# A change to a kernel

A Trainium2 kernel in Tile for eight cores. Each change is traced through the code before it is run; then its result is given, and at the end why.

## The inputs

From the reference program:

~~~python
kernel_name = 'mk_decoder_preln_d1_seqx_r4_a5c9f9'
~~~

The reference program's inputs, by name, type and shape, before any split over the cores:

~~~text
x: bfloat16 [16, 256, 256]
ctx_1024: bfloat16 [16, 256, 256]
L0_attn_w_qkv: bfloat16 [256, 768]
L0_attn_w_out: bfloat16 [256, 256]
L0_attn_b_out: bfloat16 [256]
L0_xattn_ln_media_w: bfloat16 [256]
L0_xattn_ln_media_b: bfloat16 [256]
L0_xattn_ln_lat_w: bfloat16 [256]
L0_xattn_ln_lat_b: bfloat16 [256]
L0_xattn_Wq: bfloat16 [256, 512]
L0_xattn_Wk: bfloat16 [256, 512]
L0_xattn_Wv: bfloat16 [256, 512]
L0_xattn_Wout: bfloat16 [512, 256]
L0_ffn_Wm: bfloat16 [256, 256]
L0_ffn_bm: bfloat16 [256]
L0_ffn_expert_emb: bfloat16 [32, 16]
L0_ffn_W1: bfloat16 [16, 32, 128]
L0_ffn_b1: bfloat16 [16, 128]
L0_ffn_W2: bfloat16 [16, 128, 32]
L0_ffn_b2: bfloat16 [16, 32]
L0_ffn_Wo: bfloat16 [256, 256]
L0_ffn_bo: bfloat16 [256]
~~~

## The kernel

This version passes the check below. Parts that the changes do not touch are left out, as marked.

~~~python
import contextlib
import itertools
import numpy as np
from concourse import bass, mybir
from concourse.kernels.custom_comms.operand import DstId, remote_transfer
from concourse.libnrt import (
    TRN2_NUM_CORES_PER_NODE as NODE,
    PhysicalAddress,
    get_dma_mask_from_physical,
    logical_to_physical_core_id,
)
BF = mybir.dt.bfloat16
F32 = mybir.dt.float32
ALU = mybir.AluOpType
ACTF = mybir.ActivationFunctionType
AX = mybir.AxisListType
EPS = 1e-5
RMAX = 1.0e18
RMIN = 1.0e-18
BIG = 1.0e9
def input_shard_spec():
    sh = (("core_a", "core_b", "hbm"), None, None)
    return {"x": sh, "ctx_1024": sh}
# ... lines 24 to 58 left out
def kernel(tc, ins, outs):
# ... lines 60 to 64 left out
    with contextlib.ExitStack() as es:
        pool = lambda n, b, **k: es.enter_context(tc.tile_pool(name=n, bufs=b, **k))
# ... lines 67 to 71 left out
        def ps(g, shape, dt=F32):
            t = mmp.tile([128, 512], F32, name=f"mm{g}", tag=f"mm{g}")
            ap = t[:]
            if dt == BF:
                ap = ap.bitcast(BF)
            n = int(np.prod(shape[1:]))
            ap = ap[:, 0:n]
            if len(shape) == 3:
                ap = ap.rearrange("p (a b) -> p a b", a=shape[1])
            elif len(shape) == 4:
                ap = ap.rearrange("p (a b c) -> p a b c", a=shape[1], b=shape[2])
            return ap
        HM = 12
        def ring(pat, **k):
            return wp.tile([128, 1024], BF, name="hm", tag="hm", bufs=HM)[:].rearrange(pat, **k)
        def bg():
            return big.tile([128, 2, 512], F32, name="bgt", tag="bgt")
        def mm(out, l, r, start=True, stop=True):
            nc.tensor.matmul(out, l, r, start=start, stop=stop)
        def wload(name, src, shape, q=None):
            t = cp.tile(shape, BF, name=name)
            (q or nc.sync).dma_start(out=t[:], in_=src)
            return t
        cf = cp.tile([128, 88], F32, name="cf")
        rt = cp.tile([128, 2, 256], F32, name="rt")
        x_sb = [wload("x0", ins["x"][0].rearrange("(p j) d -> p j d", j=2), [128, 2, 256])]
        nc.scalar.dma_start(out=cf[:], in_=cf_d[:])
        wqkv = cp.tile([128, 2, 768], BF, name="wqkv")
# ... lines 100 to 105 left out
        nhalf = cp.tile([128, 2], F32, name="nhalf")
        nc.gpsimd.memset(nhalf[:], -0.5)
        warm = cp.tile([128, 2], F32, name="warm")
        nc.scalar.activation(warm[:], nhalf[:], ACTF.Exp)
        zero = cp.tile([128, 512], BF, name="zero")
        nc.vector.memset(zero[:].bitcast(F32), 0.0)
        vec = cp.tile([128, 128], BF, name="vec")
# ... lines 113 to 123 left out
        sa = cp.tile([128, 536], F32, name="sa")
        selA = sa[:, 0:512].bitcast(BF).rearrange("p (h m) -> p h m", h=8)
        selG = sa[:, 524:536].bitcast(BF)
        w1 = cp.tile([128, 2, 16, 128], BF, name="w1")
        w1m = cp.tile([128, 6, 128], BF, name="w1m")
        w2 = cp.tile([128, 6, 3, 32], BF, name="w2")
        b1r = cp.tile([128, 128], BF, name="b1r")
        embD = cp.tile([128, 64], BF, name="embD")
        b2bd = cp.tile([128, 2, 128], BF, name="b2bd")
        def load_ffn():
            for t in (embD[:], b2bd[:].rearrange("p c o -> p (c o)"), w1m[:].rearrange("p b i -> p (b i)")):
                nc.gpsimd.memset(t.bitcast(F32), 0.0)
            nc.gpsimd.memset(w2[:, 4:6, 2, :], 0.0)
            for a in range(4):
                nc.sync.dma_start(out=embD[32 * a:32 * a + 32, 16 * a:16 * a + 16], in_=ins["L0_ffn_expert_emb"][:, :])
            for a in range(2):
                nc.sync.dma_start(out=w1[32 * a:32 * a + 32, a], in_=ins["L0_ffn_W1"].rearrange("e d i -> d e i"))
            for a in range(3):
                n = min(6, 16 - 6 * a)
                nc.sync.dma_start(out=w2[:, 0:n, a, :], in_=ins["L0_ffn_W2"][6 * a:6 * a + n].rearrange("b i o -> i b o"))
            nc.sync.dma_start(out=sa[:], in_=sa_d[:])
            nc.sync.dma_start(out=b1r[96:112], in_=ins["L0_ffn_b1"][:, :])
            for a in range(3):
                n = min(6, 16 - 6 * a)
                nc.sync.dma_start(out=w1m[32 * a:32 * a + 32, 0:n], in_=ins["L0_ffn_W1"][6 * a:6 * a + n].rearrange("b d i -> d b i"))
            for h in range(8):
                nc.sync.dma_start(out=b2bd[16 * h:16 * h + 16, h // 4, 32 * (h % 4):32 * (h % 4) + 32], in_=ins["L0_ffn_b2"][:, :])
            nc.sync.dma_start(out=bo[:], in_=ins["L0_ffn_bo"][:].partition_broadcast(128))
        wo = cp.tile([128, 2, 256], BF, name="wo")
        bo = cp.tile([128, 256], BF, name="bo")
        va_ = [cp.tile([128, 2, 16, 17], BF, name=f"va{b}") for b in range(2)]
        xv_ = [cp.tile([128, 4, 8, 65], BF, name=f"xv{b}") for b in range(2)]
        RC = cp.tile([128, 2, 2, 24], F32, name="RC")
        ones = cp.tile([128, 1], BF, name="ones")
        ones_r = cp.tile([1, 128], BF, name="ones_r")
        vecT = cp.tile([128, 26], F32, name="vecT")
        b2T = cp.tile([128, 2, 128], BF, name="b2T")
        b2wo = cp.tile([128, 256], BF, name="b2wo")
# ... lines 162 to 164 left out
        def setup_x():
            pv = ps(0, [128, 128], BF)
            nc.tensor.transpose(pv, vec[:], ident)
            nc.vector.tensor_copy(vecT[:], pv[:, 0:26])
        def setup_ffn():
            nc.sync.dma_start(out=wo[:], in_=ins["L0_ffn_Wo"].rearrange("(c p) n -> p c n", p=128))
            for b in range(6):
                nc.gpsimd.tensor_scalar(w1m[96:112, b, :], b1r[96:112], sa[96:112, 512 + b:513 + b], sa[96:112, 518 + b:519 + b], op0=ALU.mult, op1=ALU.add)
        def setup_b2():
            pb = ps(1, [128, 2, 128], BF)
            for c in range(2):
                nc.tensor.transpose(pb[:, c], b2bd[:, c], ident)
            nc.vector.tensor_copy(b2T[:], pb)
            pw = ps(1, [128, 256])
            for c in range(2):
                mm(pw, b2T[:, c], wo[:, c, :], c == 0, c == 1)
            nc.vector.tensor_copy(b2wo[:], pw)
        def set_ones():
            for v in va_:
                nc.gpsimd.memset(v[:, :, :, 16:17], 1.0)
            for v in xv_:
                nc.gpsimd.memset(v[:, :, :, 64:65], 1.0)
            nc.gpsimd.memset(ones[:], 1.0)
            nc.gpsimd.memset(ones_r[:], 1.0)
        gs = cp.tile([24, 512], BF, name="gs")
        gd = nc.dram_tensor("groups", [24, 512], BF, kind="Internal")
        od = nc.dram_tensor("onehots", [96, 512], BF, kind="Internal")
        hmask = [ring("p (h t) -> p h t", h=4) for _ in range(2)]
        def set_hmask():
            for h in range(8):
                nc.gpsimd.tensor_copy(hmask[h // 4][:, h % 4], cf[:, 80 + h:81 + h].to_broadcast([128, 256]))
        def warm_up(n):
            t = ps(1, [128, 512])
            for _ in range(n):
                mm(t, zero[:, 0:128], zero[:])
        def stats(src, j, mv):
            st = wp.tile([128, 6], F32, name="st", tag="st", bufs=16)
            nc.vector.bn_stats(st[:], src)
            nc.vector.bn_aggr(mv[:, j, :], st[:])
        def ln_factor(mv, tag, double=False):
            ve = wp.tile([128, 2], F32, name="ve", tag="ve" + tag)
            nc.vector.tensor_scalar(ve[:], mv[:, :, 1], 1.0 + EPS if double else 1.0, EPS * EPS if double else EPS, op0=ALU.mult, op1=ALU.add)
            rs = wp.tile([128, 2], F32, name="rs", tag="rs" + tag)
            nc.gpsimd.tensor_tensor(rs[:], ve[:], nhalf[:, 0:2], op=ALU.pow)
            return mv, rs
        def ln_stats(src, tag, factor=True):
            mv = wp.tile([128, 2, 2], F32, name="mv", tag="mv" + tag)
            for j in range(2):
                stats(src[:, j, :], j, mv)
            return ln_factor(mv, tag) if factor else mv
        def ln_apply(b, src, st):
            mv, rs = st
            xn = wp.tile([128, 2, 256], BF, name="xn", tag="xn", bufs=6)
            for j in range(2):
                nc.vector.tensor_scalar(xn[:, j, :], src[:, j, :], mv[:, j, 0:1], rs[:, j:j + 1], op0=ALU.subtract, op1=ALU.mult)
            pt = ps(b, [128, 2, 256], BF)
            for c in range(2):
                for j in range(2):
                    nc.tensor.transpose(pt[:, c, 128 * j:128 * j + 128], xn[:, j, 128 * c:128 * c + 128], ident)
            return pt
        def run(*gens):
            for g in gens:
                for _ in g:
                    pass
        S = [dict() for _ in range(2)]
        def attn_norm(b):
            pt = ln_apply(b, x_sb[b][:], S[b]["st"])
            xnT = wp.tile([128, 2, 256], BF, name="xnT", tag="xnT")
            nc.scalar.copy(xnT[:], pt)
            S[b].update(xnT=xnT, qk=cp.tile([128, 2, 2, 256], BF, name=f"qk{b}"), qT=cp.tile([128, 2, 8, 256], BF, name=f"qT{b}"))
        def attn_qk(b, c2):
            xnT = S[b]["xnT"]
            if (b, c2) == (0, 0):
                t = bg()
                parts = [(slice(0, 2), t[:])]
                outs_ = [t[:, i] for i in range(2)]
            else:
                parts = [(slice(i, i + 1), ps(b, [128, 1, 512])) for i in range(2)]
                outs_ = [p[1][:, 0] for p in parts]
            for i, t in enumerate(outs_):
                o = 256 * i + 128 * c2
                for c in range(2):
                    mm(t[:, 0:256], wqkv[:, c, o:o + 128], xnT[:, c, :], c == 0, c == 1)
                for c in range(2):
                    mm(t[:, 256:512], wr[:, c, o:o + 128], xnT[:, c, :], c == 0, c == 1)
                S[b]["qkp", c2] = parts
                yield
        def attn_rope(b, c2):
            qk, qT = S[b]["qk"], S[b]["qT"]
            t1 = wp.tile([128, 2, 256], BF, name="t1", tag="t1")
            t2 = wp.tile([128, 2, 256], BF, name="t2", tag="t2")
            for sl, t in S[b]["qkp", c2]:
                n = sl.stop - sl.start
                nc.vector.tensor_tensor(t1[:, sl], t[:, :, 0:256], rt[:, 0].unsqueeze(1).to_broadcast([128, n, 256]), op=ALU.mult)
                nc.vector.tensor_tensor(t2[:, sl], t[:, :, 256:512], rt[:, 1].unsqueeze(1).to_broadcast([128, n, 256]), op=ALU.mult)
            nc.vector.tensor_tensor(qk[:, c2], t1[:], t2[:], op=ALU.add)
            for i in range(2):
                nc.vector.tensor_tensor(qT[:, c2, 4 * i:4 * i + 4], qk[:, c2, 0].unsqueeze(1).to_broadcast([128, 4, 256]), hmask[i], op=ALU.mult)
        def attn_v(b):
            xnT = S[b]["xnT"]
            pvv = ps(b, [128, 2, 256])
            for j in range(2):
                for c in range(2):
                    mm(pvv[:, j], xnT[:, c, 128 * j:128 * j + 128], wqkv[:, c, 512:768], c == 0, c == 1)
            (nc.scalar.copy if b else nc.vector.tensor_copy)(va_[b][:, :, :, 0:16], pvv.rearrange("p j (h d) -> p j h d", d=16))
        def new_P():
            return wp.tile([128, 8192], BF, name="P", tag="P")
        def attn_scores(b):
            P = S[b]["P"] = new_P()
            qT, kT = S[b]["qT"], S[b]["qk"]
            for c in range(2):
                for r2 in range(2):
                    for kt in range(2):
                        t = bg()
                        for ri in range(2):
                            h = 4 * r2 + 2 * ri
                            mm(t[:, ri, :], kT[:, c, 1, 128 * kt:128 * kt + 128], qT[:, c, h:h + 2].rearrange("p h t -> p (h t)"))
                        o = 4096 * kt + 2048 * c + 1024 * r2
                        nc.scalar.activation(P[:, o:o + 1024], t[:].rearrange("p r q -> p (r q)"), ACTF.Exp, scale=0.25)
                        yield
        def safe_block(b, s_ps, n, scale, dsts):
            nm = wp.tile([128, 1], F32, name="snm", tag="snm")
            nc.vector.tensor_reduce(nm[:], s_ps, axis=AX.X, op=ALU.max, negate=True)
            nc.vector.tensor_scalar(nm[:], nm[:], scale, None, op0=ALU.mult)
            e = wp.tile([128, 512], BF, name="sex", tag="sex", bufs=1)
            nc.scalar.activation(e[:, 0:n], s_ps, ACTF.Exp, bias=nm[:], scale=scale)
            pt = ps(b, [128, n], BF)
            for k in range(n // 128):
                nc.tensor.transpose(pt[:, 128 * k:128 * k + 128], e[:, 128 * k:128 * k + 128], ident)
            nc.vector.tensor_copy(dsts, pt.rearrange("p (k q) -> p k q", q=128))
        def attn_scores_safe(b):
            P = S[b]["P"] = new_P()
            qT, kT = S[b]["qT"], S[b]["qk"]
            Pv = P[:].rearrange("p (k h q) -> p k h q", k=2, h=16)
            for j in range(2):
                for h in range(16):
                    c = h // 8
                    sp = ps(b, [128, 256])
                    mm(sp, qT[:, c, h % 8, 128 * j:128 * j + 128], kT[:, c, 1, :])
                    safe_block(b, sp, 256, 0.25, Pv[:, :, h, 128 * j:128 * j + 128])
        def attn_out(b):
            s = S[b]
            va = va_[b]
            Pv = s["P"][:].rearrange("p (k h q) -> p k h q", k=2, h=16)
            x1 = s["x1"] = rp.tile([128, 2, 256], F32, name="x1", tag="x1")
            os_, oTs = [], []
            for j in range(2):
                po = ps(b, [128, 16, 17])
                for c in range(2):
                    for h in range(8 * c, 8 * c + 8):
                        for kt in range(2):
                            mm(po[:, h, :], Pv[:, kt, h, 128 * j:128 * j + 128], va[:, kt, h, :], kt == 0, kt == 1)
                    if c == 0:
                        yield
                rc = RC[:, b, j, 0:16]
                nc.vector.reciprocal(rc, po[:, :, 16])
                o = wp.tile([128, 16, 16], BF, name="o", tag=f"o{b}")
                nc.vector.tensor_tensor(o[:], po[:, :, 0:16], rc.unsqueeze(2).to_broadcast([128, 16, 16]), op=ALU.mult)
                os_.append(o)
                yield
            for j in range(2):
                pt2 = ps(b, [128, 2, 128], BF)
                for c in range(2):
                    nc.tensor.transpose(pt2[:, c, :], os_[j][:].rearrange("p h d -> p (h d)")[:, 128 * c:128 * c + 128], ident)
                oT = wp.tile([128, 2, 128], BF, name="oT", tag=f"oT{b}")
                nc.vector.tensor_copy(oT[:], pt2)
                oTs.append(oT)
                yield
            mv = s["zmv"] = wp.tile([128, 2, 2], F32, name="mv", tag="mvz")
            for j in range(2):
                py = ps(b, [128, 256])
                mm(py, ones_r[:], bout[:], True, False)
                for c in range(2):
                    mm(py, oTs[j][:, c, :], wout[:, c, :], False, c == 1)
                nc.vector.tensor_tensor(x1[:, j, :], py, x_sb[b][:, j, :], op=ALU.add)
                stats(x1[:, j, :], j, mv)
                yield
        def x_ctx(b, g):
            kv, xk, xv = S[b]["kv"], S[b]["xk"], S[b]["xv"]
            pt = ln_apply(g, c_sb[b][:], S[b]["cst"])
            yield
            for c in range(2):
                nc.vector.tensor_scalar(kv[:, c, 0:256], pt[:, c, :], vecT[:, 0 + c:1 + c], vecT[:, 2 + c:3 + c], op0=ALU.mult, op1=ALU.add)
            yield
            t = bg()
            tk = t[:].rearrange("p a (m t) -> p (a m) t", m=2)
            for m in range(4):
                for c in range(2):
                    mm(tk[:, m], wk[:, c, 128 * m:128 * m + 128], kv[:, c, 0:256], c == 0, c == 1)
            nc.scalar.copy(xk[:, :, 0:256], tk)
            yield
            t = bg()
            for kt in range(2):
                for c in range(2):
                    mm(t[:, kt], kv[:, c, 128 * kt:128 * kt + 128], wv[:, c, :], c == 0, c == 1)
            nc.scalar.copy(xv[:, 0:2, :, 0:64], t[:].rearrange("p k (h d) -> p k h d", d=64))
        def x_k(b, half, m2, g=None, act=False):
            kv, xk = S[b]["kv"], S[b]["xk"]
            pk = ps(b if g is None else g, [128, 2, 256])
            for mi in range(2):
                m = 2 * m2 + mi
                for c in range(2):
                    mm(pk[:, mi, :], wk[:, c, 128 * m:128 * m + 128], kv[:, c, 256 * half:256 * half + 256], c == 0, c == 1)
            (nc.scalar.copy if act else nc.vector.tensor_copy)(xk[:, 2 * m2:2 * m2 + 2, 256 * half:256 * half + 256], pk)
        def x_v(b, half, g=None, act=False):
            kv, xv = S[b]["kv"], S[b]["xv"]
            for k2 in range(2):
                kt = 2 * half + k2
                pvv = ps(b if g is None else g, [128, 512])
                for c in range(2):
                    mm(pvv, kv[:, c, 128 * kt:128 * kt + 128], wv[:, c, :], c == 0, c == 1)
                (nc.scalar.copy if act else nc.vector.tensor_copy)(xv[:, kt, :, 0:64], pvv.rearrange("p (h d) -> p h d", d=64))
                yield
        def x_norm(b):
            s = S[b]
            st = ln_factor(s["zmv"], "z", True)
            yield
            pt = ln_apply(b, s["x1"][:], st)
            yield
            for c in range(2):
                nc.vector.tensor_scalar(s["kv"][:, c, 256:512], pt[:, c, :], vecT[:, 4 + c:5 + c], vecT[:, 6 + c:7 + c], op0=ALU.mult, op1=ALU.add)
            s["xq"] = ring("p (m t) -> p m t", m=4)
            yield
        def x_q(b, m2):
            kv, xq = S[b]["kv"], S[b]["xq"]
            pk = ps(b, [128, 2, 256])
            for mi in range(2):
                m = 2 * m2 + mi
                for c in range(2):
                    mm(pk[:, mi, :], wq[:, c, 128 * m:128 * m + 128], kv[:, c, 256:512], c == 0, c == 1)
            (nc.scalar.copy if b == m2 == 0 else nc.vector.tensor_copy)(xq[:, 2 * m2:2 * m2 + 2, :], pk)
        def x_scores(b, k2, m2):
            s = S[b]
            xk, xq = s["xk"], s["xq"]
            Pv = s["P"][:].rearrange("p (h k q) -> p h k q", h=8, k=4)
            for c in (2 * m2, 2 * m2 + 1):
                t = bg()
                for ki in range(2):
                    kt = 2 * k2 + ki
                    for r in range(2):
                        mm(t[:, r, 256 * ki:256 * ki + 256], xk[64 * r:64 * r + 64, c, 128 * kt:128 * kt + 128], xq[64 * r:64 * r + 64, c, :])
                nc.scalar.activation(Pv[:, 2 * c:2 * c + 2, 2 * k2:2 * k2 + 2, :].rearrange("p r k q -> p r (k q)"), t[:], ACTF.Exp, scale=0.125)
                yield
        def x_scores_safe(b):
            s = S[b]
            xk, xq = s["xk"], s["xq"]
            Pv = s["P"][:].rearrange("p (h k q) -> p h k q", h=8, k=4)
            for j in range(2):
                for h in range(8):
                    rows = slice(64 * (h % 2), 64 * (h % 2) + 64)
                    sp = ps(b, [128, 512])
                    mm(sp, xq[rows, h // 2, 128 * j:128 * j + 128], xk[rows, h // 2, :])
                    safe_block(b, sp, 512, 0.125, Pv[:, h, :, 128 * j:128 * j + 128])
        def x_out(b):
            s = S[b]
            xv, x1 = s["xv"], s["x1"]
            Pv = s["P"][:].rearrange("p (h k q) -> p h k q", h=8, k=4)
            x2 = s["x2"]
            o2 = [wp.tile([128, 8, 64], BF, name="xo", tag=f"xo{b}") for _ in range(2)]
            for hh in range(2):
                for j in range(2):
                    po = ps(b, [128, 4, 65])
                    for h4 in range(4):
                        h = 4 * hh + h4
                        for kt in range(4):
                            mm(po[:, h4, :], Pv[:, h, kt, 128 * j:128 * j + 128], xv[:, kt, h, :], kt == 0, kt == 3)
                        if h4 == 1:
                            yield
                    rc = RC[:, b, j, 16 + 4 * hh:20 + 4 * hh]
                    nc.vector.reciprocal(rc, po[:, :, 64])
                    nc.vector.tensor_tensor(o2[j][:, 4 * hh:4 * hh + 4, :], po[:, :, 0:64], rc.unsqueeze(2).to_broadcast([128, 4, 64]), op=ALU.mult)
                    yield
            oTs = []
            for j in range(2):
                pt2 = ps(b, [128, 4, 128], BF)
                for c in range(4):
                    nc.tensor.transpose(pt2[:, c, :], o2[j][:].rearrange("p h d -> p (h d)")[:, 128 * c:128 * c + 128], ident)
                oT = wp.tile([128, 4, 128], BF, name="xoT", tag=f"xoT{b}")
                nc.vector.tensor_copy(oT[:], pt2)
                oTs.append(oT)
                yield
            mv = s["fmv"] = wp.tile([128, 2, 2], F32, name="mv", tag="mvf")
            for j in range(2):
                py = ps(b, [128, 256])
                for c in range(4):
                    mm(py, oTs[j][:, c, :], wo2[:, c, :], c == 0, c == 3)
                nc.vector.tensor_tensor(x2[:, j, :], py, x1[:, j, :], op=ALU.add)
                stats(x2[:, j, :], j, mv)
                yield
        def bad_flag():
            rcf = RC[:].rearrange("p b j h -> p (b j h)")
            fx = wp.tile([128, 2], F32, name="fmx", tag="fmx")
            nc.vector.tensor_reduce(fx[:, 0:1], rcf, axis=AX.X, op=ALU.max)
            nc.vector.tensor_reduce(fx[:, 1:2], rcf, axis=AX.X, op=ALU.min)
            g1 = wp.tile([128, 1], F32, name="fg1", tag="fg1")
            nc.vector.tensor_scalar(g1[:], fx[:, 0:1], RMAX, None, op0=ALU.is_le)
            nc.vector.scalar_tensor_tensor(good[:], fx[:, 1:2].to_broadcast([128, 32]), RMIN, g1[:].to_broadcast([128, 32]), op0=ALU.is_ge, op1=ALU.mult)
            with tc.collective(replica_groups=[list(range(8))], shared_outs=[goods[:]], sems=1) as cc:
                inc = cc.remote_dma_broadcast_einops(goods[:], good[:], remote_sem=cc.sems[0], repeat="R p f -> S p R f")
                cc.wait_inc(cc.sems[0], inc, acquire=[goods[:]])
        def bad_sum():
            pf = ps(0, [128, 256])
            mm(pf[0:1, :], ones[:], goods[:].rearrange("p r f -> p (r f)"))
            ft = wp.tile([1, 1], F32, name="fft", tag="fft")
            nc.vector.tensor_reduce(ft[:], pf[0:1, :], axis=AX.X, op=ALU.add)
            nc.vector.tensor_scalar(fl[:], ft[:], 128.0 * 256 - 0.5, None, op0=ALU.is_lt)
        def rexp(x, tmp):
            nc.scalar.activation(x, x, ACTF.Tanh, scale=0.5)
            nc.vector.tensor_scalar(tmp, x, -1.0, 1.0, op0=ALU.mult, op1=ALU.add)
            nc.vector.reciprocal(tmp, tmp)
            nc.vector.scalar_tensor_tensor(x, x, 1.0, tmp, op0=ALU.add, op1=ALU.mult)
        def ffn_pre(b):
            s = S[b]
            st = ln_factor(s["fmv"], "f")
            yield
            pt = ln_apply(b, s["x2"][:], st)
            fT = wp.tile([128, 2, 256], BF, name="fT", tag="fT")
            nc.vector.tensor_copy(fT[:], pt)
            yield
            ph = ps(b, [128, 2, 256])
            for c2 in range(2):
                for c in range(2):
                    mm(ph[:, c2], wm[:, c, 128 * c2:128 * c2 + 128], fT[:, c, :], c == 0, c == 1)
            for c2 in range(2):
                nc.vector.tensor_scalar(s["hT"][:, c2, :], ph[:, c2], vecT[:, 8 + c2:9 + c2], None, op0=ALU.add)
            yield
        def new_R(bs):
            R = new_P()
            for i, b in enumerate(bs):
                S[b]["t4"] = R[:, 4096 * i:4096 * i + 2048].rearrange("p (h t) -> p h t", h=8)
                S[b]["ohT"] = R[:, 4096 * i + 2048:4096 * i + 2816].rearrange("p (k t) -> p k t", k=3)
                nc.gpsimd.memset(R[96:128, 4096 * i:4096 * i + 2048].bitcast(F32), float(np.array([0x3F803F80], np.uint32).view(np.float32)[0]))
        def ffn_route(b):
            s = S[b]
            hT, t4 = s["hT"], s["t4"]
            pl = ps(1, [128, 16, 16])
            for j in range(2):
                for c in range(2):
                    mm(pl[:, 8 * j + 4 * c:8 * j + 4 * c + 4, :].rearrange("p h e -> p (h e)"), hT[:, c, 128 * j:128 * j + 128], embD[:])
            t4v = t4.rearrange("p (c hp) t -> p hp c t", c=2)
            for hp in range(2 if b == 0 else 0, 4):
                for a in range(3):
                    nc.sync.dma_start(out=t4v[32 * a:32 * a + 32, hp], in_=hT[32 * hp:32 * hp + 32])
            B3 = [128, 16, 16]
            f32 = lambda n, shape: wp.tile(shape, F32, name=n, tag=n, bufs=1)
            L, Lm, E = (f32(n, B3) for n in ("L", "Lm", "E"))
            N, D, tp, tq = (f32(n, [128, 16, 8]) for n in ("N", "D", "tp", "tq"))
            mx, w, d, sm = f32("mx", [128, 2, 16]), f32("w", [128, 2, 16]), f32("d12", [128, 16]), f32("sm", [128, 16])
            U, W = (wp.tile([128, 2, 16, 16], BF, name=n, tag=n, bufs=1) for n in "UW")
            wide = lambda a: a.unsqueeze(2).to_broadcast(B3)
            nc.vector.tensor_tensor(L[:], pl, cf[:, 64:80].unsqueeze(1).to_broadcast(B3), op=ALU.add)
            nc.vector.tensor_reduce(mx[:, 0], L[:], axis=AX.X, op=ALU.max)
            nc.gpsimd.tensor_tensor(E[:], L[:], wide(mx[:, 0]), op=ALU.subtract)
            nc.vector.tensor_tensor(U[:, 0], L[:], wide(mx[:, 0]), op=ALU.is_equal)
            nc.vector.scalar_tensor_tensor(Lm[:], U[:, 0], -3.0e38, L[:], op0=ALU.mult, op1=ALU.add)
            nc.vector.tensor_reduce(mx[:, 1], Lm[:], axis=AX.X, op=ALU.max)
            nc.vector.tensor_tensor(d[:], mx[:, 1], mx[:, 0], op=ALU.subtract)
            nc.vector.tensor_tensor(U[:, 1], Lm[:], wide(mx[:, 1]), op=ALU.is_equal)
            s["U"] = U
            yield
            nc.scalar.activation(E[:], E[:], ACTF.Tanh, scale=0.5)
            g = nc.vector
            g.tensor_tensor(tp[:], E[:, :, 0:8], E[:, :, 8:16], op=ALU.mult)
            g.tensor_tensor(tq[:], E[:, :, 0:8], E[:, :, 8:16], op=ALU.add)
            g.tensor_scalar(N[:], tp[:], -1.0, 1.0, op0=ALU.mult, op1=ALU.add)
            g.scalar_tensor_tensor(D[:], tp[:], 1.0, tq[:], op0=ALU.add, op1=ALU.subtract)
            for m in (4, 2, 1):
                lo, hi = slice(0, m), slice(m, 2 * m)
                g.tensor_tensor(tp[:, :, lo], N[:, :, lo], D[:, :, hi], op=ALU.mult)
                g.tensor_tensor(tq[:, :, lo], N[:, :, hi], D[:, :, lo], op=ALU.mult)
                g.tensor_tensor(N[:, :, lo], tp[:, :, lo], tq[:, :, lo], op=ALU.add)
                g.tensor_tensor(D[:, :, lo], D[:, :, lo], D[:, :, hi], op=ALU.mult)
            rexp(d[:], w[:, 1])
            nc.vector.reciprocal(sm[:], N[:, :, 0])
            nc.vector.scalar_tensor_tensor(w[:, 0], D[:, :, 0], 0.5, sm[:], op0=ALU.mult, op1=ALU.mult)
            nc.vector.tensor_tensor(w[:, 1], w[:, 0], d[:], op=ALU.mult)
            for k in range(2):
                nc.vector.tensor_tensor(W[:, k], U[:, k], wide(w[:, k]), op=ALU.mult)
            nc.vector.tensor_tensor(s["wd"][:], W[:, 0], W[:, 1], op=ALU.add)
            Ww = W[:].rearrange("p k h e -> p (k h) e")
            nc.vector.tensor_reduce(s["wa"][:, :, 0:2], Ww[:, :, 0:12].rearrange("p h (a b) -> p h a b", b=6), axis=AX.X, op=ALU.add)
            nc.vector.tensor_reduce(s["wa"][:, :, 2], Ww[:, :, 12:16], axis=AX.X, op=ALU.add)
            yield
        def ffn_turn(b):
            U, ohT = S[b]["U"], S[b]["ohT"]
            pu = ps(1, [128, 2, 256], BF)
            for k in range(2):
                for j in range(2):
                    nc.tensor.transpose(pu[:, k, 128 * j:128 * j + 128], U[:, k, 8 * j:8 * j + 8].rearrange("p h e -> p (h e)"), ident)
            nc.vector.tensor_copy(ohT[:, 0:2], pu)
        def ffn_turn_w(b):
            wd, ohT = S[b]["wd"], S[b]["ohT"]
            pu = ps(1, [128, 256], BF)
            for j in range(2):
                nc.tensor.transpose(pu[:, 128 * j:128 * j + 128], wd[:, 8 * j:8 * j + 8].rearrange("p h e -> p (h e)"), ident)
            nc.vector.tensor_copy(ohT[:, 2], pu)
        def ffn_dense(b):
            s = S[b]
            hT, wd, cmb = s["hT"], s["wd"], s["cmb"]
            acc = wp.tile([128, 2, 4, 32], BF, name="acc", tag="acc", bufs=1)
            for g in range(4):
                y = [ps(b, [128, 4, 4, 32]) for _ in range(2)]
                for ei in range(4):
                    e = 4 * g + ei
                    t = bg()
                    for r in range(2):
                        mm(t[:, r, :], w1[:, r, e, :], hT[:].rearrange("p c t -> p (c t)"))
                    hm = ring("p (r c t) -> p r c t", r=2, c=2)
                    nc.scalar.activation(hm.rearrange("p r c t -> p r (c t)"), t[:], ACTF.Gelu, bias=vecT[:, 10 + e:11 + e])
                    for r in range(2):
                        for j in range(2):
                            for c in range(2):
                                mm(y[r][:, 2 * j + c, ei, :], hm[:, r, c, 128 * j:128 * j + 128], w2[:, e % 6, e // 6, :])
                    yield
                Ym = wp.tile([128, 2, 4, 4, 32], BF, name="Ym", tag="Ym")
                for r in range(2):
                    wv_ = wd[:].rearrange("p (jc hp) e -> p jc hp e", hp=4)[:, :, r, 4 * g:4 * g + 4]
                    nc.vector.tensor_tensor(Ym[:, r], y[r], wv_.unsqueeze(3).to_broadcast([128, 4, 4, 32]), op=ALU.mult)
                y1 = wp.tile([128, 2, 4, 2, 32], BF, name="y1", tag="y1")
                Yv, yv = Ym[:].rearrange("p r g e o -> p (r g) e o"), y1[:].rearrange("p r g e o -> p (r g) e o")
                q = nc.gpsimd if g else nc.vector
                q.tensor_tensor(yv, Yv[:, :, 0:2], Yv[:, :, 2:4], op=ALU.add)
                av = acc[:].rearrange("p r g o -> p (r g) o")
                if g == 0:
                    q.tensor_tensor(av, yv[:, :, 0], yv[:, :, 1], op=ALU.add)
                    continue
                y2 = wp.tile([128, 2, 4, 32], BF, name="y2", tag="y2", bufs=1)
                q.tensor_tensor(y2[:].rearrange("p r g o -> p (r g) o"), yv[:, :, 0], yv[:, :, 1], op=ALU.add)
                if g < 3:
                    q.tensor_tensor(acc[:], acc[:], y2[:], op=ALU.add)
                else:
                    q.tensor_tensor(cmb[:, :, 0:2, :].rearrange("p g r o -> p r g o"), acc[:], y2[:], op=ALU.add)
        def add_bo(b):
            for j in range(2):
                nc.gpsimd.tensor_tensor(S[b]["x2"][:, j, :], S[b]["x2"][:, j, :], bo[:], op=ALU.add)
        def ffn_mask_far():
            oh = S[1]["ohT"][:, 0:2].rearrange("p k t -> p (k t)")
            pg = ps(1, [128, 512])
            mm(pg[0:24], selG, oh)
            nc.vector.tensor_copy(gs[:], pg[0:24])
            nc.sync.dma_start(out=od[:, :], in_=oh[32:128])
            nc.sync.dma_start(out=gd[:, :], in_=gs[:])
            for i, m in enumerate(M):
                nc.gpsimd.memset(m[96:128].rearrange("p h n -> p (h n)").bitcast(F32), 0.0)
                for a in range(3):
                    nc.sync.dma_start(out=m[32 * a:32 * a + 32], in_=gd[8 * a + 2 * i + 2:8 * a + 2 * i + 4, :].unsqueeze(0).to_broadcast([32, 2, 512]))
                nc.sync.dma_start(out=m[96:112], in_=od[32 * i:32 * i + 32, :].rearrange("(h e) n -> e h n", e=16))
        def ffn_mask(b, p, far=False):
            X = wp.tile([128, 2, 2, 256], BF, name="X", tag="X", bufs=3)
# ... lines 614 to 634 left out
        BB = (0, 4, 5, 1, 2, 3)
        def ffn_mid(b, p, X, bb):
            hm = ring("p (r n) -> p r n", r=2)
            t = bg()
            for hi in range(2):
                mm(t[:, hi, :], w1m[:, bb, :], X[:, hi].rearrange("p k t -> p (k t)"))
            nc.scalar.activation(hm, t[:], ACTF.Gelu)
            return hm
        def ffn_out(b, p, hm):
            wa, cmb = S[b]["wa"], S[b]["cmb"]
            Ym = wp.tile([128, 2, 2, 2, 96], BF, name="Ym", tag="Ym")
# ... lines 646 to 660 left out
            y1 = wp.tile([128, 2, 2, 96], BF, name="y1", tag="y1")
            nc.vector.tensor_tensor(y1[:], Ym[:, :, 0], Ym[:, :, 1], op=ALU.add)
            y2 = wp.tile([128, 2, 2, 32], BF, name="y2m", tag="y2m")
# ... lines 664 to 667 left out
        def ffn_out_half(b, p, hm):
            Ym = wp.tile([128, 2, 2, 2, 96], BF, name="Ym", tag="Ym")
# ... lines 670 to 681 left out
        def ffn_out_end(b, p, hm):
            Ym = wp.tile([128, 2, 2, 2, 96], BF, name="Ym", tag="Ym")
# ... lines 684 to 692 left out
            y1 = wp.tile([128, 2, 2, 96], BF, name="y1", tag="y1")
            nc.vector.tensor_tensor(y1[:], Ym[:, :, 0], Ym[:, :, 1], op=ALU.add)
            y2 = wp.tile([128, 2, 2, 32], BF, name="y2m", tag="y2m")
# ... lines 696 to 698 left out
        def half_mm(py, hm, t, k, h, bb, start, stop):
            o_ = 256 * h + 128 * k
            w = 64 if bb > 3 else 96
            mm(py[:, k, h, 0:w], hm[:, t, o_:o_ + 128], w2[:, bb].rearrange("p a o -> p (a o)")[:, 0:w], start, stop)
        def half_weigh(b, p, t, py, Ym):
            j = p - 4
            wa = S[b]["wa"][:].rearrange("p (k j h) a -> p k j h a", k=2, j=2)
            nc.vector.tensor_tensor(Ym[:, t].rearrange("p k h (a o) -> p k (h a) o", o=32), py.rearrange("p k h (a o) -> p k (h a) o", o=32), wa[:, :, j, 4 + 2 * t:6 + 2 * t, :].rearrange("p k h a -> p k (h a)").unsqueeze(3).to_broadcast([128, 2, 6, 32]), op=ALU.mult)
        def half_sum(b, p, t, py, Ym):
            half_weigh(b, p, t, py, Ym)
            j, cmb = p - 4, S[b]["cmb"]
            q = nc.vector if t else nc.gpsimd
            y1 = wp.tile([128, 2, 96], BF, name="y1h", tag="y1h")
            q.tensor_tensor(y1[:], Ym[:, t, 0], Ym[:, t, 1], op=ALU.add)
            y2 = wp.tile([128, 2, 32], BF, name="y2h", tag="y2h")
            q.tensor_tensor(y2[:], y1[:, :, 0:32], y1[:, :, 32:64], op=ALU.add)
            q.tensor_tensor(cmb[:, 2 * j + 1, 2 * t:2 * t + 2, :], y2[:], y1[:, :, 64:96], op=ALU.add)
        def ffn_weigh(b, p, hi, py, Ym):
            nc.vector.tensor_tensor(Ym[:, hi].rearrange("p k j (a o) -> p (k j) a o", o=32), py.rearrange("p k j (a o) -> p (k j) a o", o=32), S[b]["wa"][:].rearrange("p (kj h) a -> p h kj a", h=8)[:, 2 * p + hi].unsqueeze(3).to_broadcast([128, 4, 3, 32]), op=ALU.mult)
        def ffn_masked(seq, X, done, mid={}, far=False):
            rows = {3: (0, 1), 4: (0,), 5: (1,)}
            out, late, end = iter(()), None, iter(())
            for i, (b, p) in enumerate(seq):
                if not X:
                    X.append(ffn_mask(b, p))
                hm = {}
                last = i == len(seq) - 1 and p > 3
                own = ffn_out_end(b, p, hm)
                for n, bb in enumerate(BB):
                    hm[bb] = ffn_mid(b, p, X[0], bb)
                    if n == 1 and i + 1 < len(seq) and len(X) < 2:
                        X.append(ffn_mask(*seq[i + 1], far=far and seq[i + 1][0] == 1 and seq[i + 1][1] > 0))
                    go(out, end)
                    if last and n < 3:
                        go(out)
                    if last and n == 2:
                        end = done(late[0], rows[late[1]])
                    if last and n > 3:
                        go(own, own)
                if late and late[1] in rows and not last:
                    end = done(late[0], rows[late[1]])
                out, late = own if last else (ffn_out_half if p > 3 else ffn_out)(b, p, hm), (b, p)
                X.pop(0)
                for f in mid.get(i, ()):
                    f()
            run(end)
            end = done(late[0], rows[late[1]])
            if late[0]:
                go(end)
            run(out, end)
        def ffn_tail(b, js):
            s = S[b]
            cmb, ohT, x2, ot = s["cmb"], s["ohT"], s["x2"], s["ot"]
            cTs, pfs = {}, {}
            def start(j):
                pfs[j] = ps(0, [128, 256])
                mm(pfs[j], ohT[:, 2, 128 * j:128 * j + 128], b2wo[:], True, False)
            def turn(j, c):
                if c == 0:
                    pcs[j] = ps(b if len(js) > 1 else 0, [128, 2, 128], BF)
                    cTs[j] = wp.tile([128, 2, 128], BF, name="cT", tag="cT", bufs=4)
                nc.tensor.transpose(pcs[j][:, c, :], cmb[:, 2 * j + c].rearrange("p h o -> p (h o)"), ident)
                nc.vector.tensor_copy(cTs[j][:, c, :], pcs[j][:, c, :])
            def add(j, c):
                mm(pfs[j], cTs[j][:, c, :], wo[:, c, :], False, c == 1)
            pcs = {}
            if b:
                for j in js:
                    start(j)
                if len(js) == 1:
                    turn(j, 0)
                    add(j, 0)
                yield
            for j in js:
                for c in range(len(js) == 1 and b, 2):
                    turn(j, c)
                yield
            for j in js:
                if not b:
                    start(j)
                for c in range(len(js) == 1 and b, 2):
                    add(j, c)
                nc.vector.tensor_tensor(ot[:, j, :], pfs[j], x2[:, j, :], op=ALU.add)
                yield
        again = nc.dram_tensor("again", [2, 7, 128, 512], BF, kind="Internal")
        good = cp.tile([128, 32], BF, name="good")
        fl = cp.tile([1, 1], mybir.dt.int32, name="ffl")
        goods = cp.tile([128, 8, 32], BF, name="goods")
        outv = outs[0].rearrange("(r b) (p j) d -> b j p r d", b=2, j=2)
        def arms():
            for arm in tc.SwitchCoreId([mybir.EngineType.Pool, mybir.EngineType.SP], n=2 * NODE):
                phys = [logical_to_physical_core_id(arm.logical % NODE - arm.logical % 8 + r, arm.node_id_4 & 1, trn_type="TRN2") for r in range(8)]
                rank = arm.logical % 8
                assert phys[rank] == arm.pa.phys
                yield rank, phys, [get_dma_mask_from_physical(p, phys[0]) for p in phys]
        def to_root(cc, rank, phys, masks, sem, src, dst):
            pa = PhysicalAddress.from_phys(phys[0])
            cc.remote_dma_fused([remote_transfer(
                dst_ids=[DstId(rid=pa.rid, pnc=pa.pnc)], dma_engine_mask=masks[rank], remote_sem=sem.sem, src=src, dst=dst)])
        def gather(cc, b, js):
            ot = S[b]["ot"]
            for j in js:
                (nc.scalar if b else nc.sync).dma_start(out=outv[b, j, :, 0, :], in_=ot[:, j])
            for rank, phys, masks in arms():
                if rank:
                    for j in js:
                        to_root(cc, rank, phys, masks, cc.sems[2 * b + j], ot[:, j], every[:, b, rank - 1, j])
                else:
                    if b == 0:
                        cc.wait_entry_barrier(synchronizes=[every, again[:]])
                    n = sum(bin(m).count("1") for m in masks[1:])
                    for j in js:
                        cc.wait_inc(cc.sems[2 * b + j], n, acquire=[every[:, b, :, j]])
                        nc.sync.dma_start(out=outv[b, j, :, 1:8, :], in_=every[:, b, :, j])
        def gather_again(cc):
            for b in range(2):
                for j in range(2):
                    nc.sync.dma_start(out=outv[b, j, :, 0, :], in_=S[b]["ot"][:, j])
            for rank, phys, masks in arms():
                if rank:
                    for b in range(2):
                        to_root(cc, rank, phys, masks, cc.sems[4], S[b]["ot"][:].rearrange("p j d -> p (j d)"), again[b, rank - 1])
                else:
                    cc.wait_inc(cc.sems[4], 2 * sum(bin(m).count("1") for m in masks[1:]), acquire=[again[:]])
                    for b in range(2):
                        nc.sync.dma_start(out=outs[0].rearrange("(r b) (p j) d -> b r p (j d)", b=2, j=2)[b, 1:8], in_=again[b])
        for b in range(2):
            S[b].update(
                ot=cp.tile([128, 2, 256], BF, name=f"ot{b}"),
                x2=cp.tile([128, 2, 256], F32, name=f"x2_{b}"),
                kv=cp.tile([128, 2, 512], BF, name=f"kv{b}"),
                xk=cp.tile([128, 4, 512], BF, name=f"xk{b}"),
                xv=xv_[b],
                hT=cp.tile([128, 2, 256], BF, name=f"hT{b}"),
                wd=cp.tile([128, 16, 16], BF, name=f"wd{b}"),
                wa=cp.tile([128, 32, 3], F32, name=f"wa{b}"),
                cmb=cp.tile([128, 4, 4, 32], BF, name=f"cmb{b}"),
            )
        M = [rt[:].bitcast(BF)] + [S[b]['kv'][:] for b in range(2)]
        A, X, O, Z, V, U, F, Q = ({} for _ in range(8))
        for b in range(2):
            A[b], O[b], Z[b], U[b], F[b] = attn_scores(b), attn_out(b), x_norm(b), x_out(b), ffn_pre(b)
            X[b] = itertools.chain(*(x_scores(b, k2, m2) for m2 in range(2) for k2 in range(2)))
            V[b] = x_v(b, 1)
            for c in range(2):
                Q[b, c] = attn_qk(b, c)
        def go(*steps):
            for g in steps:
                next(g, None)
        set_ones()
        with tc.manual_schedule():
            warm_up(10)
            for b in range(2):
                S[b]["st"] = ln_stats(x_sb[b][:], "a")
            set_hmask()
            attn_norm(0)
            go(Q[0, 0], Q[0, 0])
            attn_norm(1)
            go(Q[0, 1], Q[0, 1])
            S[0]["cst"] = ln_stats(c_sb[0][:], "c0", False)
            attn_rope(0, 0)
            go(Q[1, 0], Q[1, 0])
            go(A[0], A[0])
            attn_rope(0, 1)
            go(A[0], A[0])
            attn_rope(1, 0)
            S[0]["cst"] = ln_factor(S[0]["cst"], "c0")
            for a in range(2):
                nc.gpsimd.memset(w1[:, a].rearrange("p e i -> p (e i)").bitcast(F32), 0.0)
        run(A[0])
        attn_v(0)
        run(Q[1, 1])
        go(O[0], O[0])
        attn_rope(1, 1)
        run(A[1])
        attn_v(1)
        setup_x()
        C = [x_ctx(0, 1), x_ctx(1, 0)]
        run(O[0])
        go(C[0], C[0])
        with tc.manual_schedule(engines={mybir.EngineType.DVE, mybir.EngineType.PE, mybir.EngineType.Activation}):
            go(Z[0])
            S[1]["cst"] = ln_stats(c_sb[1][:], "c1")
            run(C[0])
            run(Z[0])
            S[0]["P"] = new_P()
            x_q(0, 0)
            x_k(0, 1, 0)
            go(X[0], X[0], C[1], C[1])
        go(X[0], X[0])
        run(O[1])
        with tc.manual_schedule(engines={mybir.EngineType.DVE, mybir.EngineType.PE, mybir.EngineType.Activation}):
            x_q(0, 1)
            x_k(0, 1, 1)
            go(Z[1], X[0], X[0], C[1], Z[1], X[0])
            run(Z[1])
            S[1]["P"] = new_P()
            x_q(1, 0)
            go(X[0], C[1])
        run(V[0])
        with tc.manual_schedule(engines={mybir.EngineType.DVE, mybir.EngineType.PE, mybir.EngineType.Activation}):
            x_k(1, 1, 0)
            go(X[1])
            x_q(1, 1)
            go(X[1], U[0], U[0])
            x_k(1, 1, 1)
            go(X[1], U[0], U[0], X[1], U[0], U[0], X[1], U[0], U[0], X[1], U[0], U[0], X[1], U[0], U[0], X[1])
        run(U[0], X[1])
        run(F[0])
        load_ffn()
        new_R([0, 1])
        D = ffn_dense(0)
        go(D)
        run(V[1])
        R = [ffn_route(b) for b in range(2)]
        run(R[0], U[1])
        ffn_turn(0)
        go(F[1])
        X0 = [ffn_mask(0, 1)]
        run(F[1])
        go(*[D] * 4)
        go(R[1])
        ffn_turn(1)
        go(*[D] * 3)
        X0.append(ffn_mask(0, 3))
        ffn_mask_far()
        run(R[1])
        run(D)
        for b in range(2):
            add_bo(b)
        setup_ffn()
        bad_flag()
        every = new_P()[:, 0:7168].rearrange("p (b r j d) -> p b r j d", b=2, r=7, j=2)
        with tc.collective(replica_groups=[list(range(8))], shared_outs=[every, again[:]], sems=5) as cc:
            def done(b, js):
                yield from ffn_tail(b, js)
                gather(cc, b, js)
            ffn_masked([(0, 1), (0, 3), (1, 0), (1, 1), (1, 4), (1, 5)], X0, done, {1: [setup_b2, lambda: ffn_turn_w(0)], 2: [lambda: ffn_turn_w(1)], 3: [bad_sum]}, far=True)
            bad = nc.values_load(fl[:], min_val=0, max_val=1, skip_runtime_bounds_check_because="the flag is a comparison's result")
            with tc.If(bad != 0, preferred_fallthrough_block=False):
                for b in range(2):
                    attn_scores_safe(b)
                    run(attn_out(b), x_norm(b))
                    S[b]["P"] = new_P()
                    for m2 in range(2):
                        x_q(b, m2)
                        x_k(b, 1, m2)
                    x_scores_safe(b)
                    run(x_v(b, 1), x_out(b), ffn_pre(b))
                    add_bo(b)
                    new_R([b])
                    run(ffn_route(b))
                    ffn_turn(b)
                    ffn_turn_w(b)
                    if b == 0:
                        run(ffn_dense(0))
                    ffn_masked([(b, p) for p in range(4) if b or p % 2], [], ffn_tail)
                gather_again(cc)
~~~

## The check

Each version is built for the chip and then run in the instruction-level simulator with its race detector on. The run must end, and the outputs must be finite and agree with the reference within bounds. A version can fail by a data race, a semaphore race, a deadlock, NaN or inf, wrong values, a read of memory that it has not written, or a refusal by the build. The simulator fills memory that was never written with NaN and refuses most reads of bytes that still belong to an earlier tile. Tile gives a tile its slot at its first write; tiles of one tag take their slots in the order in which the code first writes them, while other ready work may be reordered; a deadlock over slots is found when the kernel is built.

## Change 1, to the kernel above

~~~diff
--- before.py
+++ after.py
@@ -373,6 +373,7 @@
                 pvv = ps(b if g is None else g, [128, 512])
                 for c in range(2):
                     mm(pvv, kv[:, c, 128 * kt:128 * kt + 128], wv[:, c, :], c == 0, c == 1)
+                yield
                 (nc.scalar.copy if act else nc.vector.tensor_copy)(xv[:, kt, :, 0:64], pvv.rearrange("p (h d) -> p h d", d=64))
                 yield
         def x_norm(b):
@@ -890,21 +891,19 @@
         with tc.manual_schedule(engines={mybir.EngineType.DVE, mybir.EngineType.PE, mybir.EngineType.Activation}):
             x_q(0, 1)
             x_k(0, 1, 1)
-            go(Z[1], X[0], X[0], C[1], Z[1], X[0])
+            go(Z[1], X[0], X[0], V[0], C[1], Z[1], V[0], X[0])
             run(Z[1])
             S[1]["P"] = new_P()
+            go(V[0])
             x_q(1, 0)
-            go(X[0], C[1])
-        run(V[0])
-        with tc.manual_schedule(engines={mybir.EngineType.DVE, mybir.EngineType.PE, mybir.EngineType.Activation}):
+            go(X[0], C[1], U[0], U[0], X[1], U[0], U[0])
             x_k(1, 1, 0)
-            go(X[1])
+            go(X[1], U[0], U[0], X[1], U[0], U[0])
             x_q(1, 1)
-            go(X[1], U[0], U[0])
+            go(X[1], U[0], U[0], X[1], U[0], U[0])
             x_k(1, 1, 1)
-            go(X[1], U[0], U[0], X[1], U[0], U[0], X[1], U[0], U[0], X[1], U[0], U[0], X[1], U[0], U[0], X[1])
-        run(U[0], X[1])
-        run(F[0])
+            go(F[0], X[1], X[1], F[0], X[1], F[0])
+        run(X[1], F[0])
         load_ffn()
         new_R([0, 1])
         D = ffn_dense(0)
~~~

### Trace

1. Hunks in order.
 - Hunk 1, `x_v`: a new `yield` between the two matmuls into `pvv` (tag `mm0` for b=0, or `mm1` for b=1) and the copy into `xv[:, kt, :, 0:64]`.
 - Hunk 2a: two `V[0]` steps enter the `go(Z[1], ...)` line, and a separate `go(V[0])` follows `new_P()`.
 - Hunk 2b: `run(V[0])` and one schedule boundary are removed, so the two manual blocks become one.
 - Hunk 2c: the `U[0]` and `X[1]` steps are respread. Three `F[0]` steps enter the block, and `run(U[0], X[1])`, `run(F[0])` become `run(X[1], F[0])`. Tags touched include `mm0`, `mm1`, `bgt`, `P`, `xn`, `xo0`, `xoT0`, `fT`. No semaphore, shape or index changes.

2. Steps in the new `x_v(0, 1)`. The generator body for `k2 = 0` (kt = 2) is matmuls, yield, copy, yield. For `k2 = 1` (kt = 3) it is the same.
 - next 1: matmuls kt=2.
 - next 2: copy into `xv[:, 2, :, 0:64]`.
 - next 3: matmuls kt=3.
 - next 4: copy into `xv[:, 3, :, 0:64]`.
 - next 5: exhausted.
 Four calls are therefore needed for all the work; before the change two calls sufficed.

3. How many calls does `V[0]` get? `go(Z[1], X[0], X[0], V[0], C[1], Z[1], V[0], X[0])` gives two, and `go(V[0])` gives one. `go` is `next(g, None)` once per argument. The total is three. The old `run(V[0])`, which would have drained the generator, is deleted. The later `run(V[1])` drains only the b=1 generator. So the printed code suspends `V[0]` at its third yield, and the copy for kt=3 is never issued.

4. Does anything else write `xv_[0][:, 3, :, 0:64]` before it is read? `set_ones` writes `v[:, :, :, 64:65]`, which is only the ones column. `x_ctx(0, 1)` ends with `nc.scalar.copy(xv[:, 0:2, :, 0:64], ...)`, which is kt 0 and 1. `x_v` next 2 writes kt 2. In the If branch `run(x_v(b, 1), x_out(b), ffn_pre(b))` would write kt 3, but that comes after the whole main path. `xv_` is made by `cp.tile([128, 4, 8, 65], BF, name=f"xv{b}")` with its own name, so nothing shares the tag. The 8 × 64 bf16 values per partition at kt=3 (1024 bytes) have no writer.

5. Who reads them? The first `U[0]` step runs `x_out(0)` with hh=0, j=0, h=0 and 1: `mm(po[:, h4, :], Pv[:, h, kt, 128 * j:128 * j + 128], xv[:, kt, h, :], kt == 0, kt == 3)` for kt 0 to 3. At kt=3 the moving operand is `xv[:, 3, 0, :]`, 65 columns. Columns 0 to 63 were never written and column 64 holds 1.0. The simulator fills the former with NaN. The middle trip (hh=0, j=1) and the last (hh=1, j=1, h=7) read the kt=3 slice too, the last of them for another head. This follows directly from program text; no schedule can insert the missing copy.

6. Where do the bytes go? `po[:, :, 64]` stays finite, because it uses only column 64, so `RC` and the bad flag do not react. `o2` takes `po[:, :, 0:64]` times the reciprocal, so the unwritten contents reach `oT`, `py`, `x2[:, j, :]` and `stats`. From there they reach `ot` and the output of b=0. The safe branch would not be taken on account of them.

7. Could the build stop earlier on a slot deadlock? The number of `mm0` buffers is in lines left out. Between V next 1 and V next 2 the intervening work is `C[1]` next 3, which uses `bg()`, and `Z[1]` next 2, which uses `ps(1, ...)`. Neither takes `mm0`, so the kt=2 tile is drained before `mm0` is needed again. The kt=3 tile is written by its matmuls and has no reader, so its release depends only on those matmuls. `U[0]` can then take the next `mm0` tile. No cycle appears in the printed lines.

8. Are the other generators fully driven and in a legal order? `X[0]` gets 2 + 2 + 3 + 1 = 8 steps, all before `U[0]` step 1, so `P` for b=0 is complete. `U[0]` gets 4 + 4 + 4 = 12 steps against 8 + 2 + 2 yields, so `x2` and `fmv` are done before `F[0]`. `C[1]` gets 2 earlier and 2 here; its fourth call performs the final `xv` copy and ends.

9. `X[1]` runs m2 outer and k2 inner. Step 1 (k2=0, c=0) needs `x_q(1, 0)` and `C[1]` next 3; both precede it. Steps 2 and 3 follow `x_k(1, 1, 0)`, and step 3 is the first with k2=1. Steps 4 and 5 follow `x_q(1, 1)`, and step 5 is the first with c=2. Steps 6 to 8 follow `x_k(1, 1, 1)`, needed from step 7. `S[1]["P"]` is set before them, and `run(O[1])` has already issued the last readers of b=1's earlier P. These orders hold.

10. `F[0]` gets three steps: `ln_factor`, then `ln_apply` with the `fT` copy, then the `hT` write. All three pieces are issued, and `run(X[1], F[0])` only exhausts them. `hT` is written before `ffn_dense(0)`. The parallel change for b=1 is safe: `run(V[1])` drains all four steps before `run(R[0], U[1])`.

11. PSUM side of the suspended group: `pvv` for kt=3 is a closed start/stop group and is simply never evacuated. The Trainium skill (PSUM — Partial Sum Buffer) says a `first_mm` matmul clears the written bits of its bank over its quadrants, so the next group beginning with `start=True` in that bank is unaffected by it.

12. Weighing. One fault is certain on every schedule: the fourth `V[0]` step is missing, so `x_out(0)` reads `xv_[0][:, 3, :, 0:64]` without a writer. It is met at the first `U[0]` matmul with kt=3, long before any output is compared. The build has no evident reason to refuse, as the tile has a slot from the `set_ones` memset. The forecast is a read of never-written memory; its NaN contents would be the visible form if the simulator reports the value rather than the read.

Verdict before the run: it reads memory that it has not written, or goes out of bounds (chance of passing: 2 in 100).

### Result

The version read memory that it had not written, or went out of bounds.

~~~text
concourse.bass_interp.WorkerFailure: Worker process crashed during simulation: 1 (exit code 1), 2 (exit code 1), 3 (exit code 1), 4 (exit code 1), 5 (exit code 1), 6 (exit code 1), 7 (exit code 1), 8 (exit code 1)
Worker 1 raised RuntimeError: Attempt to read data for sbuf tensor xv0_163 (id: 35) accessed memory that's partially uninitialized
(The other workers' errors are in this exception's `raised`, and on stderr.)
~~~

## Trying a fix

Steps 3 to 5 found it: `xv0_163` is `xv_[0]`, whose kt=3 copy needs a fourth `V[0]` call. The block must supply it before the first `U[0]`; beside `X[0]` it keeps the matmul and copy split. `V[1]` and the If branch's `x_v` are drained.

~~~diff
--- before.py
+++ after.py
@@ -897,5 +897,5 @@
             go(V[0])
             x_q(1, 0)
-            go(X[0], C[1], U[0], U[0], X[1], U[0], U[0])
+            go(X[0], V[0], C[1], U[0], U[0], X[1], U[0], U[0])
             x_k(1, 1, 0)
             go(X[1], U[0], U[0], X[1], U[0], U[0])
~~~

The fourth call writes `xv_[0][:, 3, :, 0:64]` before `x_out(0)` reads it, and it releases the `mm0` tile before `U[0]` asks for one. `x_q(1, 0)` between matmul and copy uses `mm1`, so no slot cycle appears. The other generators' counts fit: eight for `X[1]`, twelve for `U[0]`, three for `F[0]`. The remaining risk is a second fault that the early read hid, in an order resting on left-out buffer counts; it looks small. Chance of passing: 91 in 100.

The patched version passed the check.

The run confirms that the fourth `V[0]` call closes the fault and that the order built with it passes; the patched version was not run on a chip. The patch cures the fault: the kt=3 values are computed before their first reader. It gives up no part of the change. Another place is the `go(V[0])` line, as `run(V[0])`, which would put the copy straight after its matmuls.

## Why change 1 failed

The rule, that unwritten bytes may as a rule not be read, is the checker's, shown by the message. Before the change, `run(V[0])` protected these lines: it drained the generator before the first `U[0]` step, however many steps it had.

A chip would be harmed as well (not run): the code would multiply the probabilities for kt=3 by whatever lies in SBUF, while `RC` uses only the ones column, so `bad_flag` would not see it through b=0's cross-attention sums.

The trace in hindsight. The forecast and its cause were right. Steps 2 to 5 decided it, and they hold.

Step 7 rested on the unprinted buffer count of `mm0`; the failing version's reaching the simulator settles its doubt about a slot deadlock. The orders in steps 8 to 10 are supported by the pass of the patched version, which adds one `V[0]` step and leaves the order of the other steps as it was.

To carry over. When a `yield` is added to a generator whose `run` is replaced by single `next` calls, count the steps its work now needs against the calls that remain, and check that each write is issued before the first reader of its bytes.
